# A change to a kernel

A Trainium2 kernel in raw Bass. Each change is traced through the code before it is run; then its result is given, and at the end why.

## The kernel

This version passes the check below. Parts that the changes do not touch are left out, as marked.

~~~python
from contextlib import ExitStack
import concourse.bass as bass
from concourse import mybir
F32 = mybir.dt.float32
F32R = mybir.dt.float32r
F16 = mybir.dt.float16
I32 = mybir.dt.int32
U32 = mybir.dt.uint32
ALU = mybir.AluOpType
ACT = mybir.ActivationFunctionType
AX_X = mybir.AxisListType.X
P = 128
BATCH = 2
SEQ = 4096
TOKENS = BATCH * SEQ
D = 256
DC = D // P
GROUP = 512
GT = GROUP // P
GROUPS = SEQ // GROUP
# ... lines 21 to 26 left out
    def wait_ge(self, sem, value):
        if value > self.passed.get(sem.name, 0):
            self.engine.wait_ge(sem, self.base.get(sem.name, 0) + value)
            self.passed[sem.name] = value
    def count_on(self, sem, base):
        self.base[sem.name], self.passed[sem.name] = base, 0
class Stage:
    def __init__(self, nc, ctx, sems, name):
        self.nc, self.ctx, self.sems, self.name = nc, ctx, sems, name
    def sb(self, name, shape, dtype=F32):
        return self.ctx.enter_context(self.nc.sbuf_tensor(f"{name}_sb", shape, dtype))
    def ring(self, name, n, shape, dtype=F32):
        return [self.sb(f"{name}{i}", shape, dtype) for i in range(n)]
    def ps(self, name, shape):
        return self.ctx.enter_context(self.nc.psum_tensor(name, shape, F32))
    def sem(self, name):
        return self.sems.enter_context(self.nc.semaphore(f"{self.name}_{name}"))
    def sem_ring(self, name, n):
        return [self.sem(f"{name}{i}") for i in range(n)]
# ... lines 46 to 53 left out
def merge(main, ahead):
    for _ in main:
        if ahead is not None and next(ahead, "end") == "end":
            ahead = None
    if ahead is not None:
# ... lines 59 to 68 left out
def along(main, side):
    for _ in main:
        if side is not None:
# ... lines 72 to 76 left out
class Constants(Stage):
    def __init__(self, nc, ctx, sems):
        super().__init__(nc, ctx, sems, "consts")
# ... lines 80 to 91 left out
class Fence:
    def __init__(self, nc, sems):
        self.sem = sems.enter_context(nc.semaphore("stage_end"))
# ... lines 95 to 102 left out
class LayerNorm(Stage):
    def __init__(self, nc, ctx, sems, name):
        super().__init__(nc, ctx, sems, name)
        self.stats = self.sb(f"{name}_stats", [P, GT, 6])
        self.moments = self.sb(f"{name}_moments", [P, GT, 2])
        self.rstd = self.sb(f"{name}_rstd", [P, 2, GT])
        self.s_stats = self.sem("stats")
        self.s_moments = self.sem("moments")
        self.s_eps = self.sem("eps")
        self.s_rstd = self.sem("rstd")
        self.s_normed = self.sem("normed")
def norm_statistics_vector(e, w, k, src, call):
    n = len(src)
    w.wait_ge(k.s_normed, call * n)
    for j in range(n):
        e.bn_stats(k.stats[:, j, :], src[j]).then_inc(k.s_stats, 1)
        w.wait_ge(k.s_stats, call * n + j + 1)
        e.bn_aggr(k.moments[:, j, :], k.stats[:, j, :]).then_inc(k.s_moments, 1)
def norm_rstd_gpsimd(e, w, k, consts, n, call):
    w.wait_ge(k.s_moments, (call + 1) * n)
    e.tensor_scalar(k.rstd[:, 0, 0:n], k.moments[:, 0:n, 1], LN_EPS, None, ALU.add).then_inc(k.s_eps, 1)
    w.wait_ge(k.s_eps, call + 1)
    w.wait_ge(consts.ready, CONSTS_READY)
    e.tensor_tensor(k.rstd[:, 1, 0:n], k.rstd[:, 0, 0:n], consts.minus_half[:, 0:n], ALU.pow).then_inc(k.s_rstd, 1)
def norm_shift_gpsimd(e, w, k, n, call):
    e.tensor_scalar(k.shift[:, 0, 0:n], k.moments[:, 0:n, 0], -1.0, None, ALU.mult).then_inc(k.s_shift, 1)
    w.wait_ge(k.s_shift, 2 * call + 1)
    w.wait_ge(k.s_rstd, call + 1)
    e.tensor_tensor(k.shift[:, 1, 0:n], k.shift[:, 0, 0:n], k.rstd[:, 1, 0:n], ALU.mult).then_inc(k.s_shift, 1)
def norm_apply_vector(e, w, k, src, dst, call):
    w.wait_ge(k.s_rstd, call + 1)
    for j in range(len(src)):
        e.tensor_scalar(dst[j], src[j], k.moments[:, j, 0:1], k.rstd[:, 1, j:j + 1],
                        ALU.subtract, ALU.mult).then_inc(k.s_normed, 1)
class KeysValues(Stage):
    def __init__(self, nc, ctx, sems):
        super().__init__(nc, ctx, sems, "kv")
        self.k16 = self.sb("k_low", [P, SEQ], F32R)
        self.k_hi = self.sb("k_hi", [P, SEQ], F32R)
        self.k_lo = self.sb("k_lo", [P, SEQ], F32R)
        self.v = self.sb("v_low_hi_lo", [P, SEQ // P, 3 * P], F32R)
HID_BANKS = 3
X_BUFFERS = 3
G_BUFFERS = 4
SLOTS = FFN_LAG + 1
ALL_HID = 8 * GROUPS
LN_STATS_AT = (8, 9)
LN_RSTD_AT = 10
# ... lines 151 to 158 left out
KEEPS = 5
class Layer0Weights(Stage):
    def __init__(self, nc, ctx, sems, a):
        super().__init__(nc, ctx, sems, "w0")
# ... lines 163 to 181 left out
        self.s_alpha = self.sem("alpha1_alpha2")
    def raw_room(self, room, ffn):
        self.raw_w1T = room.sb("w1T_raw", [P, DC, self.hidden])
        self.raw_w2T = room.sb("w2T_raw", [P, self.hb, D])
        self.raw_qkv = room.sb("qkv_raw", [P, 3 * DC, D])
# ... lines 187 to 192 stand in the diff
        self.wv_low = flat[:, 3 * D:4 * D].rearrange("p (c n) -> p c n", c=DC)
QKV_AT = -GROUP_LEAD
LATER_AT = QKV_AT + 9
LOW_AT = -13
M_AT = -12
# ... lines 198 to 210 left out
        for half in range(2):
# ... lines 212 to 221 left out
def weights0_vector(e, w, k, ffn, n):
    m_bank, other_bank = ffn.out_bank(1, 0), ffn.out_bank(1, 1)
# ... lines 224 to 233 left out
        for half in range(2):
# ... lines 235 to 238 left out
    if n == M_OUT_AT:
# ... lines 240 to 242 left out
        e.scalar_tensor_tensor(k.m_lo[:, :, :], both(m_bank), float(D) ** -0.5, f32(k.m_hi[:, :, :]), ALU.mult, ALU.subtract).then_inc(k.s_products, 1)
# ... lines 244 to 246 left out
    if n == VO_OUT_AT:
# ... lines 248 to 250 left out
        e.tensor_tensor(k.vo_lo[:, :, :], both(m_bank), f32(k.vo_hi[:, :, :]), ALU.subtract).then_inc(k.s_products, 1)
# ... lines 252 to 261 left out
def weights0_tensor(e, w, k, consts, ffn, n):
    m_bank, other_bank = ffn.out_bank(1, 0), ffn.out_bank(1, 1)
# ... lines 264 to 279 left out
        w.wait_ge(k.s_later, 48)
        w.wait_ge(k.s_products, 2)
        product(k.wv_low, 2 * DC, k.raw_wo)
class Ffn0(Stage):
    def __init__(self, nc, ctx, sems):
# ... lines 285 to 299 stand in the diff
        self.s_xt_16 = self.sem("xt_16")
        self.s_xt_hi = self.sem("xt_hi")
        self.s_xt_lo = self.sem("xt_lo")
        self.s_kv = self.sem("kv")
        self.s_hid = self.sem("hidden")
        self.s_gelu = self.sem("gelu")
        self.s_h_hi = self.sem("h_hi")
        self.s_h_lo = self.sem("h_lo")
        self.s_out = self.sem("out")
# ... lines 309 to 314 stand in the diff
    first = b * GROUPS
    for n in range(-GROUP_LEAD, ALL_HID + GATES_AT + 1):
        if 0 <= n < ALL_HID:
            hidden(8 * first + n)
        if 0 <= n - FFN_LAG < ALL_HID:
            out(8 * first + n - FFN_LAG)
        for g in range(GROUPS):
            if 0 <= n - 8 * g + GROUP_LEAD < GROUP_LEAD:
                load(first + g, n - 8 * g + GROUP_LEAD)
            if 0 < n - 8 * g - 7 <= GATES_AT:
# ... lines 325 to 337 stand in the diff
                    k.g_out[G % G_BUFFERS][:, :, :]).then_inc(k.s_g_saved[G % G_BUFFERS], 16)
    def after(G, s):
        if s == GATES_AT and G % 2:
            save(G - 1)
            save(G)
    ffn0_order(b, nothing, nothing, load, after, lambda n: weights0_sync(e, w, wt, a, n))
def ffn0_landings(k, b):
    n = (b + 1) * GROUPS
# ... lines 346 to 371 stand in the diff
            w.wait_ge(k.s_hid, 8 * (G - 1))
            e.tensor_tensor(k.xt_lo[G % 2][:, :], k.turn_bank[:, :], f32(k.xt_hi[G % 2][:, :]), ALU.subtract).then_inc(k.s_xt_lo, 1)
        if s == TURN1_AT + 2:
            cols = slice(G % GROUPS * GROUP, (G % GROUPS + 1) * GROUP)
            w.wait_ge(k.s_xt_hi, 2 * G + 2)
            e.tensor_tensor(kv.k_lo[:, cols], k.turn_bank[:, :], f32(kv.k_hi[:, cols]), ALU.subtract).then_inc(k.s_xt_lo, 1)
    def lower(H):
        w.wait_ge(k.s_h_hi, H + 1)
        w.wait_ge(k.s_out, H - SLOTS + 1)
        e.tensor_tensor(k.h_lo[H % SLOTS][:, :], k.hid_banks[H % HID_BANKS][:, :], f32(k.h_hi[H % SLOTS][:, :]),
                        ALU.subtract).then_inc(k.s_h_lo, 1)
# ... lines 383 to 387 left out
    def after(G, s):
        i = part(SCALE_AT, s)
        if i is not None:
# ... lines 391 to 393 left out
            w.wait_ge(k.s_g_saved[G % G_BUFFERS], 16 * (G // G_BUFFERS))
            e.tensor_tensor(k.g_out[G % G_BUFFERS][:, 2 * i:2 * i + 2, :], k.out_bank(G, i)[:, :].rearrange("p (t d) -> p t d", t=2),
                            wt.alpha2[:, :].unsqueeze(1).broadcast_to([P, 2, D]), ALU.mult).then_inc(k.s_alpha, 1)
    ffn0_order(b, hidden, nothing, load, after, lambda n: weights0_vector(e, w, wt, k, n))
def ffn0_gpsimd(e, w, k, wt, kv, consts, b):
    def keep(G):
        g = G % GROUPS
        x, blocks = k.x[G % X_BUFFERS], slice(g * GT, (g + 1) * GT)
        low, high = kv.v[:, blocks, 0:P], kv.v[:, blocks, P:2 * P]
        w.wait_ge(k.ln.s_normed, GT * (G + 1))
        w.wait_ge(k.s_kv, KEEPS * G)
        e.tensor_scalar(k.x_16[:, :, :], x[:, :, 0:P], 1.0, 0.0, ALU.mult, ALU.add).then_inc(k.s_kv, 1)
        e.tensor_scalar(high, x[:, :, P:D], 1.0, 0.0, ALU.mult, ALU.add).then_inc(k.s_kv, 1)
        w.wait_ge(k.s_kv, KEEPS * G + 1)
        e.tensor_scalar(low, k.x_16[:, :, :], 1.0, 0.0, ALU.mult, ALU.add).then_inc(k.s_kv, 1)
# ... lines 409 to 415 stand in the diff
        if s == TURN0_AT + 2:
            cols = slice(G % GROUPS * GROUP, (G % GROUPS + 1) * GROUP)
            w.wait_ge(k.s_xt_16, G + 1)
            e.tensor_scalar(kv.k16[:, cols], k.xt_16[G % 2][:, :], 1.0, 0.0, ALU.mult, ALU.add).then_inc(k.s_kv, 1)
    def after(G, s):
        if s == BIAS_AT:
            g_out = k.g_out[G % G_BUFFERS][:, :, :]
            w.wait_ge(k.s_alpha, 2 * (G + 1))
            w.wait_ge(wt.s_later, 48)
            e.tensor_tensor(g_out, g_out, wt.b2[:, :].unsqueeze(1).broadcast_to([P, GT, D]), ALU.add).then_inc(k.s_bias, 1)
    ffn0_order(b, nothing, nothing, load, after, nothing)
def ffn0_tensor(e, w, k, wt, kv, consts, b):
    def load(G, s):
        if s not in (TURN0_AT, TURN1_AT):
            return
        c, x = (TURN0_AT, TURN1_AT).index(s), k.x[G % X_BUFFERS]
        w.wait_ge(k.ln.s_normed, GT * (G + 1))
# ... lines 433 to 436 left out
        turned.then_inc(k.s_turned, 1)
    def hidden(H):
        G, f = divmod(H, 8)
        g = G % GROUPS
        cols = slice(g * GROUP, (g + 1) * GROUP)
# ... lines 442 to 450 left out
        G, block = divmod(H, 8)
# ... lines 452 to 467 left out
def ffn0_scalar(e, w, k, wt, kv, b):
    def load(G, s):
        if s == TURN0_AT + 1:
            w.wait_ge(k.s_turned, 2 * G + 1)
            w.wait_ge(k.s_kv, KEEPS * (G - 1))
# ... lines 473 to 475 left out
        if s == TURN1_AT + 1:
            g = G % GROUPS
            w.wait_ge(k.s_turned, 2 * G + 2)
            e.activation(kv.k_hi[:, g * GROUP:(g + 1) * GROUP], k.turn_bank[:, :], ACT.Copy).then_inc(k.s_xt_hi, 1)
# ... lines 480 to 493 left out
    def gate(G):
        g_out = k.g_out[G % G_BUFFERS][:, :, :]
        w.wait_ge(k.s_bias, G + 1)
        e.activation(g_out, g_out, ACT.Silu).then_inc(k.s_gate, 1)
# ... lines 498 to 503 left out
KEY_CHUNKS = SEQ // KEYS
KEY_BLOCKS = KEYS // P
TILES = SEQ // P
STEPS = TILES * KEY_CHUNKS
class Attention(Stage):
    def __init__(self, nc, ctx, sems):
        super().__init__(nc, ctx, sems, "attn")
# ... lines 511 to 514 left out
        self.q_hi = self.ring("q_hi_b", 2, [P, DC, GROUP], F32R)
        self.q_lo = self.ring("q_lo_b", 2, [P, DC, GROUP], F32R)
# ... lines 517 to 526 left out
        self.ln = LayerNorm(nc, ctx, sems, "ln1")
# ... lines 528 to 535 left out
        self.s_turned = self.sem("turned")
# ... lines 537 to 551 left out
        self.s_x = self.sem_ring("x_moved", 2)
# ... lines 553 to 558 left out
        self.s_split = self.sem("split")
        self.s_w_saved = self.sem_ring("split_saved", 2)
        self.outputs, self.q_asked = 0, 0
EXPERTS = 16
WEIGHTS = 3 * (EXPERTS + 1)
def raw_weight(a, r):
    expert, kind = divmod(r, 3)
# ... lines 566 to 571 stand in the diff
        queries(b * GROUPS, band)
    scores(first, 0)
    scores(first, 1)
    running_max(first)
    exponentials(first)
    pending = None
    for i in range(first, last + 1):
        t, c = divmod(i, KEY_CHUNKS)
        if t % TILES + GT < TILES:
# ... lines 581 to 594 left out
        if pending is not None:
            next(pending, None)
        values(i, 1)
        accumulate(i)
        if c == KEY_CHUNKS - 1:
            if pending is not None:
                finish(pending)
            pending = residual(t)
# ... lines 603 to 609 stand in the diff
        view = raw_weight(a, r)
        e.dma_start(k.w_raw[r % 2][:, :].rearrange("p (c n) -> p c n", c=view.shape[1]), view).then_inc(k.s_w_raw[r % 2], 16)
    def split_save(r):
        w.wait_ge(k.s_split, 4 * (r + 1))
# ... lines 614 to 623 stand in the diff
        w.wait_ge(k.ln.s_normed, t - 1)
        e.dma_start(x[:, :], x_dram[rows, :]).then_inc(s_x, 16)
        w.wait_ge(k.s_gated, t - 1)
        e.dma_start(k.g[t % 2][:, :], g_dram[rows, :]).then_inc(k.s_g[t % 2], 16)
        yield
        yield
        w.wait_ge(k.s_x1, t + 1)
        e.dma_start(x1_dram[rows, :], x[:, :]).then_inc(s_x, 16)
# ... lines 632 to 647 stand in the diff
        e.tensor_tensor(k.q_lo[G % 2][:, band, :], k.misc[:, :], f32(k.q_hi[G % 2][:, band, :]), ALU.subtract).then_inc(k.s_q_lo, 1)
    def running_max(i):
        t, c = divmod(i, KEY_CHUNKS)
        v = k.cols[t % 2]
        w.wait_ge(k.s_scored, 2 * (i + 1))
# ... lines 653 to 661 left out
    def turn(i, half):
# ... lines 663 to 665 left out
        e.tensor_tensor(k.pt_lo[n % 2][:, :], k.pt[n % 2][:, :], f32(k.pt_hi[n % 2][:, :]), ALU.subtract).then_inc(k.s_pt_lo, 1)
# ... lines 667 to 685 left out
    def residual(t):
# ... lines 687 to 695 left out
        e.tensor_tensor(k.yt_lo[:, :, :], k.misc[:, 0:D].rearrange("p (c q) -> p c q", c=DC), f32(k.yt_hi[:, :, :]),
                        ALU.subtract).then_inc(k.s_yt_lo, 1)
        yield
        w.wait_ge(k.s_out, t + 1)
        e.tensor_tensor(acc[:, :], k.misc[:, D:2 * D], wt.out_b[:, :], ALU.add).then_inc(k.s_biased, 1)
        yield
        w.wait_ge(k.s_x1, t + 1)
# ... lines 703 to 710 stand in the diff
        w.wait_ge(k.s_w_saved[r % 2], 32 * (r // 2))
        e.tensor_scalar(hi, raw, 1.0, 0.0, ALU.mult, ALU.add).then_inc(k.s_split, 1)
        w.wait_ge(k.s_split, 4 * r + 2 * half + 1)
        e.tensor_tensor(lo, raw, f32(hi), ALU.subtract).then_inc(k.s_split, 1)
# ... lines 715 to 722 stand in the diff
        e.tensor_tensor(acc[:, :], acc[:, :], k.g[t % 2][:, :], ALU.mult).then_inc(k.s_gated, 1)
        w.wait_ge(k.s_gated, t + 1)
        w.wait_ge(k.s_x[t % 2], 32 * n + 16)
# ... lines 726 to 731 stand in the diff
        t, c = divmod(i, KEY_CHUNKS)
        G = t // GT
        rows = slice((t % GT) * P, (t % GT + 1) * P)
        keys = slice(c * KEYS + half * BANK, c * KEYS + (half + 1) * BANK)
        out = k.scores[i % 2][:, half * BANK:(half + 1) * BANK]
# ... lines 737 to 744 left out
    def queries(G, band):
        tokens = slice((G % GROUPS) * GROUP, (G % GROUPS + 1) * GROUP)
# ... lines 747 to 756 left out
    def turn(i, half):
# ... lines 758 to 763 left out
        turned.then_inc(k.s_turned, 1)
# ... lines 765 to 797 left out
def attention_scalar(e, w, k, b):
    def exponentials(i):
# ... lines 800 to 802 left out
        w.wait_ge(k.s_turned, 2 * (i - 1))
# ... lines 804 to 807 left out
    def turn(i, half):
        n = 2 * i + half
        w.wait_ge(k.s_turned, n + 1)
# ... lines 811 to 824 left out
CHUNK = 512
CHUNKS = SEQ // CHUNK
# ... lines 827 to 831 left out
AHEAD = 2
# ... lines 833 to 835 left out
class ScanWeights(Stage):
    def __init__(self, nc, ctx, sems):
        super().__init__(nc, ctx, sems, "w1")
# ... lines 839 to 889 left out
    for half in range(2):
# ... lines 891 to 896 left out
    for half in range(2):
# ... lines 898 to 901 left out
def scan_weights_vector(e, w, k, bank, consts):
# ... lines 903 to 917 left out
    for n in range(4):
        e.tensor_copy(hi[n], raw[n]).then_inc(k.s_hi, 1)
        w.wait_ge(k.s_hi, n + 1)
        e.tensor_tensor(lo[n], raw[n], f32(hi[n]), ALU.subtract)
    w.wait_ge(k.s_select, 3)
    e.tensor_copy(k.select[:, :], k.raw_select[:, :]).then_inc(k.s_made, 1)
class Fills(Stage):
    def __init__(self, nc, ctx, sems, n):
        super().__init__(nc, ctx, sems, "fills")
# ... lines 927 to 975 left out
class Scan(Stage):
    def __init__(self, nc, ctx, sems, y_bank, decay_banks, c_bank):
        super().__init__(nc, ctx, sems, "scan")
# ... lines 979 to 1000 left out
        self.ln = LayerNorm(nc, ctx, sems, "ln_scan")
        self.ln.shift = self.sb("ln_scan_shift", [P, 2, GT])
        self.ln.s_shift = self.sem("ln_shift")
# ... lines 1004 to 1030 left out
class Helpers:
    def __init__(self):
        self.down, self.ahead = [], None
    def step(self):
# ... lines 1035 to 1037 left out
        elif self.ahead is not None and next(self.ahead, "end") == "end":
# ... lines 1039 to 1042 left out
    def end_ahead(self):
        if self.ahead is not None:
            finish(self.ahead)
            self.ahead = None
def scan_order(prepare, load_residual, load_b, broadcast_c, drive, recur, decay, read_out, add_up, keep, down):
    yield from prepare(0)
    helpers = Helpers()
    for i in range(-B_AHEAD, ITEMS + LAG + 1):
# ... lines 1051 to 1062 left out
        if 0 <= i + AHEAD < ITEMS:
            drive(i + AHEAD)
# ... lines 1065 to 1087 left out
def scan_sync(e, w, k, fills, wt, a, xn_dram, s_dram, b_dram):
    def prepare(c):
        for s in range(PREPARE_STEPS):
            if s == 0:
                if c > 0:
                    fills.wait_filled(w, "turned", c - 1, DC - 1)
                e.dma_start(k.xn[:, :, :], xn_dram[c * CHUNK:(c + 1) * CHUNK, :].rearrange("(j p) d -> p j d", p=P)).then_inc(k.s_xn, 16)
# ... lines 1095 to 1100 left out
    def rows(dram, c, pair):
        first = c * CHUNK + pair * 2 * P
        return dram[first:first + 2 * P, :].rearrange("(j p) d -> p j d", p=P)
    def load_residual(c):
        for pair in range(GT // 2):
            w.wait_ge(k.s_out[pair], 32 * c)
            e.dma_start(k.out[pair][:, :, :], rows(xn_dram, c, pair)).then_inc(k.s_out[pair], 16)
# ... lines 1108 to 1112 left out
    def down(c):
        for s in range(DOWN_STEPS):
            pair = part(PAIRS_AT, s - 2)
            if pair is not None:
# ... lines 1117 to 1123 left out
def scan_vector(e, w, k, fills, wt, consts):
    def statistics(c, half):
        w.wait_ge(k.s_xn, 16 * (c + 1))
        w.wait_ge(k.ln.s_normed, GT * c)
        for j in range(2 * half, 2 * half + 2):
            e.bn_stats(k.ln.stats[:, j, :], k.xn[:, j, :]).then_inc(k.ln.s_stats, 1)
            w.wait_ge(k.ln.s_stats, GT * c + j + 1)
            e.bn_aggr(k.ln.moments[:, j, :], k.ln.stats[:, j, :]).then_inc(k.ln.s_moments, 1)
    def turned_lower(c, ci):
# ... lines 1133 to 1135 left out
        e.tensor_tensor(k.yt_lo[:, ci, :], fills.bank("turned", c, ci), f32(k.yt_hi[:, ci, :]),
                        ALU.subtract).then_inc(fills.emptied("turned", c, ci), 1)
# ... lines 1138 to 1148 left out
    def c_lower(c):
        s = k.cc[c % 2]
        w.wait_ge(k.s_bc_hi, c + 1)
        e.tensor_tensor(s[STATES:P, :], fills.bank("bc", c, 1)[STATES:P, :], f32(s[STATES:P, :]),
                        ALU.subtract).then_inc(fills.emptied("bc", c, 1), 1)
    def prepare(c):
        for s in range(PREPARE_STEPS):
# ... lines 1156 to 1158 left out
            if half is not None:
                statistics(c, half)
            if ci is not None:
# ... lines 1162 to 1193 left out
    def down(c):
        for s in range(DOWN_STEPS):
# ... lines 1196 to 1198 left out
            if pair is not None:
# ... lines 1200 to 1202 left out
def scan_gpsimd(e, w, k, fills, wt, consts):
    A, B, C, X = (t[:, :] for t in k.temp)
    def u_lower(c):
        w.wait_ge(k.s_u_hi, c + 1)
        e.tensor_tensor(k.u_lo[:, :], k.u[c % 2][:, :], f32(k.u_hi[:, :]), ALU.subtract).then_inc(k.s_u_lo, 1)
# ... lines 1208 to 1210 left out
    def lost(c):
# ... lines 1212 to 1215 left out
        e.tensor_tensor(A, A, B, ALU.subtract).then_inc(k.s_soft, 1)
# ... lines 1217 to 1227 left out
    def prepare(c):
        for s in range(PREPARE_STEPS):
            if c == 0 and s == 0:
                scan_weights_gpsimd(e, w, wt)
            if s == STATISTICS_AT[1] + 1:
                norm_rstd_gpsimd(e, w, k.ln, consts, GT, c)
                norm_shift_gpsimd(e, w, k.ln, GT, c)
# ... lines 1235 to 1256 left out
    def gated_lower(c):
        w.wait_ge(k.s_g_hi, c + 1)
        e.tensor_tensor(k.u_lo[:, :], X, f32(k.u_hi[:, :]), ALU.subtract).then_inc(k.s_g_lo, 1)
# ... lines 1260 to 1267 left out
def scan_tensor(e, w, k, fills, wt, consts):
    def turned(c, ci):
        w.wait_ge(k.ln.s_normed, GT * (c + 1))
# ... lines 1271 to 1299 left out
    def prepare(c):
        for s in range(PREPARE_STEPS):
# ... lines 1302 to 1304 left out
            if ci is not None:
# ... lines 1306 to 1357 left out
    def down(c):
        for s in range(DOWN_STEPS):
# ... lines 1360 to 1362 left out
            if pair is not None:
# ... lines 1364 to 1366 left out
def scan_scalar(e, w, k, fills, wt):
    A, B, C, X = (t[:, :] for t in k.temp)
    def apply(c, half):
        w.wait_ge(k.ln.s_shift, 2 * c + 2)
        w.wait_ge(k.s_xn, 16 * (c + 1))
        for j in range(2 * half, 2 * half + 2):
            e.activation(k.xn[:, j, :], k.xn[:, j, :], ACT.Identity, bias=k.ln.shift[:, 1, j:j + 1],
                         scale=k.ln.rstd[:, 1, j:j + 1]).then_inc(k.ln.s_normed, 1)
# ... lines 1375 to 1435 left out
    def prepare(c):
        for s in range(PREPARE_STEPS):
# ... lines 1438 to 1440 left out
            if half is not None:
                apply(c, half)
            if ci is not None:
# ... lines 1444 to 1535 left out
class Experts(Stage):
    def __init__(self, nc, ctx, sems):
        super().__init__(nc, ctx, sems, "moe")
# ... lines 1539 to 1543 left out
        with ExitStack() as blocks:
            room = Stage(nc, blocks, sems, "blocks")
# ... lines 1546 to 1549 left out
            with ExitStack() as tmp:
                room = Stage(nc, tmp, sems, "chosen")
                self.scores = room.sb("moe_scores", [P, LISTS, SEQ // P])
                with ExitStack() as inner:
                    self.shared_room(Stage(nc, inner, sems, "shared"))
                with ExitStack() as inner:
                    self.choose_room(Stage(nc, inner, sems, "choose"))
            with ExitStack() as tmp:
                room = Stage(nc, tmp, sems, "experts")
                self.w_hi = room.ring("expert_hi", 4, [P, 1024], F32R)
                self.w_lo = room.ring("expert_lo", 4, [P, 1024], F32R)
        self.s_x = self.sem_ring("x_landed", 2)
        self.s_gather = self.sem_ring("gathered", 2)
        self.s_saved = self.sem_ring("saved", 2)
# ... lines 1564 to 1581 left out
    def shared_room(self, room):
        self.gate_raw = room.sb("gate_raw", [P, DC, EXPERTS])
        self.gate_hi = room.sb("gate_hi", [P, DC, EXPERTS], F32R)
        self.gate_lo = room.sb("gate_lo", [P, DC, EXPERTS], F32R)
        self.logits = room.ring("logits", 2, [P, GT, EXPERTS])
        self.small = room.ring("softmax_small", 2, [P, 2, GT])
        self.ws_hi = room.ring("shared_hi", 3, [P, 1024], F32R)
        self.ws_lo = room.ring("shared_lo", 3, [P, 1024], F32R)
    def choose_room(self, room):
        full = [P, LISTS, TILES]
        self.group, self.below = room.sb("group", [P, P]), room.sb("below", [P, P])
        self.lists = room.sb("lists", full)
        self.bits, self.trial, self.step = (room.sb(name, [P, 1], I32) for name in ("bits", "trial", "step"))
        self.count, self.need, self.tie, self.value = (room.sb(name, [P, 1]) for name in ("count", "need", "tie", "value"))
        self.room, self.offset = room.sb("room", [P, 1]), room.sb("offset", [P, 1])
        self.above, self.equal, self.rank, self.tmp = (room.sb(name, full) for name in ("above", "equal", "rank", "tmp"))
        self.row_i, self.iota_i = room.sb("row_i", [P, BATCH * TILES], I32), room.sb("iota_i", [P, COLS32], I32)
        self.row_f, self.iota_f = room.sb("row_f", [P, BATCH * TILES]), room.sb("iota_f", [P, COLS32])
        self.left = room.ring("onehot_left", 2, [P, TILES, 2 * ROWS16])
# ... lines 1601 to 1624 left out
def moe_sync(e, w, k, fills, a, pace, xn_dram, acc_dram, list_dram, w_dram, last):
    def load(q):
        if q >= 2:
            fills.wait_filled(w, "moe_turned", q - 2, DC - 1)
        e.dma_start(k.x[q % 2][:, :, :], xn_dram[q * GROUP:(q + 1) * GROUP, :].rearrange("(j p) d -> p j d", p=P)).then_inc(k.s_x[q % 2], 16)
    def prepare():
        e.dma_start(k.gate_raw[:, :, :], a["gateT"].rearrange("(c p) n -> p c n", p=P)).then_inc(k.s_gate_raw, 16)
        load(0)
        for kind in range(3):
            for half, slot in enumerate((k.ws_hi[kind], k.ws_lo[kind])):
                e.dma_start(f32(slot[:, :]), w_dram[half][3 * EXPERTS + kind]).then_inc(k.s_ws[kind], 16)
            yield
    def keep(q, pair):
        fills.wait_emptied(w, "moe_down", q, 2 * pair)
        fills.wait_emptied(w, "moe_down", q, 2 * pair + 1)
        rows = acc_dram[q * GROUP + pair * 2 * P:q * GROUP + (pair + 1) * 2 * P, :]
        e.dma_start(rows.rearrange("(j p) d -> p j d", p=P), k.out[pair][:, :, :]).then_inc(k.s_saved[pair], 16)
    def shared(q, s):
# ... lines 1643 to 1645 left out
        if pair is not None:
# ... lines 1647 to 1659 left out
    def fetch(r):
# ... lines 1661 to 1665 left out
        for half, slot in enumerate((k.w_hi[r % 4], k.w_lo[r % 4])):
            e.dma_start(f32(slot[:, :]), w_dram[half][r]).then_inc(k.s_w[r % 4], 16)
    def routed(q, s):
        expert, b = divmod(q - ALL_GROUPS, BATCH)
        kind = part(FETCH_AT, s)
        if b == 0 and kind is not None:
            fetch(3 * expert + kind)
    yield from moe_order(pace, prepare(), shared, choose(), routed, last)
def moe_landings(k):
    each = 16 * ALL_GROUPS
    return [(k.s_x[0], each // 2), (k.s_x[1], each // 2), (k.s_saved[0], each), (k.s_saved[1], each),
# ... lines 1677 to 1701 left out
def moe_scalar(e, w, k, fills, pace, last):
# ... lines 1703 to 1716 left out
    def scores(q):
        lg, sm = k.logits[q % 2], k.small[q % 2]
        b, tile = divmod(q * GT, TILES)
# ... lines 1720 to 1744 left out
    def choose():
        yield
        for half in range(2):
            fills.wait_filled(w, "by_list", half)
            e.activation(flat(k.equal)[:, half * BANK:(half + 1) * BANK], fills.bank("by_list", half), ACT.Copy).then_inc(fills.emptied("by_list", half), 1)
        for half in range(2):
# ... lines 1751 to 1759 left out
        for half in range(2):
            back(half, "row", k.above)
        yield
        for half in range(2):
# ... lines 1764 to 1781 left out
    def block(q, s):
        c, f, h = part(TURN_AT, s - 1), part(GATE_AT, s - 1), part(UP_AT, s - 2)
        if c is not None:
            turn(q, c)
        if f is not None:
# ... lines 1787 to 1789 left out
        if h is not None:
            upper(q, h)
    def shared(q, s):
# ... lines 1793 to 1798 left out
        if j is not None:
            keep(q, j)
    def routed(q, s):
        block(q, s)
        j = part(DOWN_AT, s - 1)
        if j is not None:
            weigh(q, j)
    yield from moe_order(pace, prepare_steps(), shared, choose(), routed, last)
def moe_gpsimd(e, w, k, fills, consts, pace, xn_dram, acc_dram, last):
    def gate_weights():
# ... lines 1809 to 1811 left out
        e.tensor_tensor(k.gate_lo[:, :, :], k.gate_raw[:, :, :], f32(k.gate_hi[:, :, :]), ALU.subtract).then_inc(k.s_gate_w, 1)
    def lower(q, f):
# ... lines 1814 to 1816 left out
        e.tensor_tensor(k.h_lo[:, f, :], k.g[f][:, :], f32(k.h_hi[:, f, :]), ALU.subtract).then_inc(k.s_h_lo, 1)
    def choose():
# ... lines 1819 to 1829 left out
        e.iota(k.row_i[:, :], [[P, BATCH * TILES]], base=0, channel_multiplier=1).then_inc(k.s_made, 1)
        e.iota(k.iota_i[:, :], [[1, COLS32]], base=0, channel_multiplier=0).then_inc(k.s_made, 1)
        yield from no_steps(CHOOSE_STEPS - 3 - 2 * LISTS)
        over_tiles = lambda ap: ap.unsqueeze(2).broadcast_to([P, TILES, ROWS16])
        for l in range(LISTS):
# ... lines 1835 to 1839 left out
            e.tensor_tensor(A[:, :, 0:ROWS16], hot, over_tiles(k.row_f[:, b * TILES:(b + 1) * TILES]), ALU.mult).then_inc(k.s_hot, 1)
# ... lines 1841 to 1848 left out
    def gather(x, j):
# ... lines 1850 to 1855 left out
        e.indirect_dma_start(k.x[x % 2][:, j, :], None, xn_dram,
# ... lines 1857 to 1866 left out
    def shared(q, s):
# ... lines 1868 to 1870 left out
        if h is not None:
            lower(q, h)
    def routed(q, s):
# ... lines 1874 to 1876 left out
        if h is not None:
            lower(q, h)
        if j is not None:
            scatter(q, j)
    yield from moe_order(pace, prepare_steps(), shared, choose(), routed, last)
def moe_vector(e, w, k, fills, consts, pace, last):
    def turn(q, c):
# ... lines 1884 to 1886 left out
        e.tensor_tensor(k.xt_lo[q % 2][:, c, :], fills.bank("moe_turned", q, c), f32(k.xt_hi[q % 2][:, c, :]),
                        ALU.subtract).then_inc(fills.emptied("moe_turned", q, c), 1)
# ... lines 1889 to 1900 left out
    def choose():
        A, E, T, R = (flat(t) for t in (k.above, k.equal, k.tmp, k.rank))
# ... lines 1903 to 1941 left out
        fills.wait_filled(w, "before", "equal")
        fills.wait_emptied(w, "need")
        e.scalar_tensor_tensor(k.room[:, :], fills.bank("before", "equal")[:, 0:1], -1.0, k.need[:, :],
                               ALU.mult, ALU.add).then_inc(fills.emptied("before", "equal"), 1)
        fills.wait_emptied(w, "before", "equal")
        w.wait_ge(k.s_pick, PICK_RANKS + 4)
        e.scalar_tensor_tensor(T, R, k.room[:, :], E, ALU.is_le, ALU.mult).then_inc(k.s_pick, 1)
# ... lines 1949 to 1952 left out
        e.tensor_scalar(T, A, -2.0 * SEQ, 2.0 * SEQ - 1.0, ALU.mult, ALU.add).then_inc(k.s_pick, 1)
        yield
        fills.wait_filled(w, "before", "above")
        e.tensor_copy(k.offset[:, :], fills.bank("before", "above")[:, 0:1]).then_inc(fills.emptied("before", "above"), 1)
        fills.wait_emptied(w, "before", "above")
        w.wait_ge(k.s_pick, PICK_RANKS + 8)
        e.scalar_tensor_tensor(T, R, k.offset[:, :], T, ALU.add, ALU.add).then_inc(k.s_pick, 1)
        at, slot, half = PICK_SLOTS, A.bitcast(I32), R.bitcast(I32)
# ... lines 1961 to 1972 left out
        for half in range(2):
            fills.wait_emptied(w, "row", half)
            fills.wait_emptied(w, "col", half)
        over_tiles = lambda ap, n: ap.unsqueeze(2).broadcast_to([P, TILES, n])
        over_cols = lambda ap, n: ap.unsqueeze(1).broadcast_to([P, TILES, n])
        for l in range(LISTS):
# ... lines 1979 to 1982 left out
            e.tensor_tensor(hot, over_tiles(k.above[:, l, :], ROWS16), over_cols(k.iota_f[:, 0:ROWS16], ROWS16), ALU.is_equal).then_inc(k.s_pick, 1)
# ... lines 1984 to 1990 left out
    def block(q, s):
        c, f = part(TURN_AT, s - 2), part(UP_AT, s - 1)
        if c is not None:
            turn(q, c)
        if f is not None:
# ... lines 1996 to 2003 left out
def moe_tensor(e, w, k, fills, consts, pace):
    def turn(q, c):
        x = q - ALL_GROUPS
        if x < 0:
            w.wait_ge(k.s_x[q % 2], 16 * (q // 2 + 1))
# ... lines 2009 to 2059 left out
    def block(q, s):
        c, g, f, j = part(TURN_AT, s), part(GATE_AT, s), part(UP_AT, s), part(DOWN_AT, s)
        if c is not None:
            turn(q, c)
        if g is not None:
            up(q, 0, "moe_gate", g)
        if f is not None:
            up(q, 1, "moe_up", f)
        if j is not None:
# ... lines 2069 to 2077 left out
        for half in range(2):
# ... lines 2079 to 2083 left out
    def choose():
        w.wait_ge(k.s_scores, ALL_GROUPS)
        for half in range(2):
# ... lines 2087 to 2106 left out
        from_counts(k.below, ends, "before", "equal")
        yield
        w.wait_ge(k.s_pick, PICK_RANKS + 7)
        from_counts(k.below, ends, "before", "above")
# ... lines 2111 to 2117 left out
        for l in range(LISTS):
# ... lines 2119 to 2123 left out
            for t in range(TILES):
                last = e.matmul(bank[0:2 * ROWS16, 0:COLS32], k.left[l % 2][:, t, :], k.right(l)[:, t, :],
                                start=(t == 0), stop=(t == TILES - 1))
# ... lines 2127 to 2135 left out
class Combine(Stage):
    def __init__(self, nc, ctx, sems, attn):
        super().__init__(nc, ctx, sems, "combine")
# ... lines 2139 to 2141 left out
        used = [(attn.s_recip, BATCH * TILES), (attn.s_xn, 16 * BATCH * TILES), (attn.s_x[0], 16 * BATCH * TILES),
                (attn.s_x[1], 16 * BATCH * TILES), (attn.s_g[0], 8 * BATCH * TILES), (attn.s_g[1], 8 * BATCH * TILES)]
        steps = BATCH * STEPS
        used += [(attn.s_chunk_max, steps), (attn.s_max, steps), (attn.s_exp, steps), (attn.s_scaled, steps), (attn.s_acc, steps),
                 (attn.s_sum, steps), (attn.s_scored, 2 * steps), (attn.s_turned, 2 * steps)]
        self.bases = used
        sems = [sem for sem, _ in used]
        self.s_landed, self.s_saved = sems[0:5], sems[5:10]
        self.s_silu, self.s_pool, self.s_vector = sems[10:13]
# ... lines 2151 to 2153 left out
def final_rows(dram, g):
    rows = dram[g * GROUP:(g + 1) * GROUP, :]
# ... lines 2156 to 2169 left out
def last_order(begin, first, second, end):
    begin()
    for g in range(ALL_GROUPS):
        if g == LAST:
            yield from no_steps(DOWN_STEPS)
        first(g)
# ... lines 2176 to 2179 left out
def combine_sync(e, w, k, scan, moe, x1_dram, s_dram, moe_dram, out_dram):
    def load(g):
# ... lines 2182 to 2185 left out
        e.dma_start(k.x[n][:, :, :], final_rows(x1_dram, g)).then_inc(k.s_landed[n], 16)
# ... lines 2187 to 2199 left out
    def first(g):
# ... lines 2201 to 2210 left out
    yield from last_order(begin, first, second, end)
def combine_scalar(e, w, k):
    def first(g):
# ... lines 2214 to 2216 left out
    yield from last_order(lambda: combine_bases(w, k), first, nothing, nothing)
def product(e, w, k, g, s_done, before):
# ... lines 2219 to 2222 left out
def add_residual(e, w, k, g, s_done, before):
    x, m = k.x[g % FINAL_SLOTS][:, :, :], k.m[g % FINAL_SLOTS][:, :, :]
    w.wait_ge(s_done, 2 * before + 1)
    e.tensor_tensor(x, x, m, ALU.add).then_inc(s_done, 1)
def combine_gpsimd(e, w, k):
    def first(g):
# ... lines 2229 to 2234 left out
    yield from last_order(lambda: combine_bases(w, k), first, second, nothing)
def combine_vector(e, w, k, fills, scan):
# ... lines 2237 to 2244 left out
    def first(g):
# ... lines 2246 to 2252 left out
    yield from last_order(lambda: combine_bases(w, k), first, second, nothing)
# ... lines 2254 to 2264 left out
def two_layers(nc, a, out_dram):
    scratch = lambda name, shape: nc.dram_tensor(name, shape, F32, kind="Internal").ap()
    g_dram = scratch("g_scratch", [TOKENS, D])
    x1_dram = scratch("x1_scratch", [TOKENS, D])
    xn_dram = scratch("xn1_scratch", [TOKENS, D])
# ... lines 2270 to 2273 left out
    w_dram = [scratch(f"w_{half}_scratch", [WEIGHTS, P, 1024]) for half in ("hi", "lo")]
    with ExitStack() as ctx:
        consts = Constants(nc, ctx, ctx)
        fence = Fence(nc, ctx)
        with ExitStack() as stage:
            kv = KeysValues(nc, stage, ctx)
            w0 = Layer0Weights(nc, stage, ctx, a)
# ... lines 2281 to 2286 stand in the diff
            w1 = ScanWeights(nc, stage, ctx)
            room = Stage(nc, stage, ctx, "layer1")
            y_bank = room.ps("y_bank", [P, BANK])
            decay_banks = [room.ps(f"decay_bank{i}", [P, CHUNK]) for i in range(DECAY_BANKS)]
            c_bank = room.ps("c_pair", [P, PAIR, CHUNK])
# ... lines 2292 to 2294 left out
            combine = Combine(nc, stage, ctx, attn)
        def tensor(e):
            w, pace = Waits(e), Pace()
            for b in range(BATCH):
                ffn0_tensor(e, w, ffn, w0, kv, consts, b)
                fence.compute(e, w, 1 + 2 * b)
                attention_tensor(e, w, attn, w0, kv, consts, b)
                fence.compute(e, w, 2 + 2 * b)
            layer1_steps(scan_tensor(e, w, scan, fills, w1, consts), moe_tensor(e, w, moe, fills, consts, pace), pace)
        def scalar(e):
            w, pace = Waits(e), Pace()
            for b in range(BATCH):
                ffn0_scalar(e, w, ffn, w0, kv, b)
                fence.compute(e, w, 1 + 2 * b)
                attention_scalar(e, w, attn, b)
                fence.compute(e, w, 2 + 2 * b)
            layer1_steps(scan_scalar(e, w, scan, fills, w1), moe_scalar(e, w, moe, fills, pace, combine_scalar(e, w, combine)), pace)
        def vector(e):
            w, pace = Waits(e), Pace()
# ... lines 2314 to 2320 stand in the diff
            w, pace = Waits(e), Pace()
            constants_gpsimd(e, w, consts)
# ... lines 2323 to 2329 stand in the diff
        def sync(e):
            w, pace = Waits(e), Pace()
# ... lines 2332 to 2338 stand in the diff
            layer1_steps(scan_sync(e, w, scan, fills, w1, a, xn_dram, s_dram, b_dram), experts, pace)
            for sem, value in scan_weights_landings(w1) + scan_landings(scan) + moe_landings(moe):
                w.wait_ge(sem, value)
            e.drain()
        block = ctx.enter_context(nc.Block())
# ... lines 2344 to 2348 left out
def kernel(**inputs):
# ... lines 2350 to 2398 left out
    return out.reshape(BATCH, SEQ, D)
~~~

## The check

Each version is built for the chip and then run in the instruction-level simulator with its race detector on. The run must end, and the outputs must be finite and agree with the reference within bounds. A version can fail by a data race, a semaphore race, a deadlock, NaN or inf, wrong values, a read of memory that it has not written, or a refusal by the build. The simulator fills memory that was never written with NaN and refuses most reads of bytes that still belong to an earlier tile.

## Change 1, to the kernel above

~~~diff
--- before.py
+++ after.py
@@ -187,6 +187,7 @@
         self.raw_wo = room.sb("wo_raw", [P, DC, D])
         self.low = room.sb("low_band", [P, 3 * DC, P], F16)
         self.raw_w1 = ffn.g_out[0:2]
+    def late_raw(self, ffn):
         flat = ffn.g_out[2][:, :, :].rearrange("p a b -> p (a b)")
         self.wk = flat[:, 0:DC * D].rearrange("p (c n) -> p c n", c=DC)
         self.wq_low = flat[:, 2 * D:3 * D].rearrange("p (c n) -> p c n", c=DC)
@@ -285,15 +286,13 @@
         super().__init__(nc, ctx, sems, "ffn")
         self.banks = [self.ps(f"ffn_bank{i}", [P, BANK]) for i in range(8)]
         self.turn_bank, self.hid_banks, self.out_banks = self.banks[0], self.banks[1:4], self.banks[4:8]
-        self.x = self.ring("x_b", X_BUFFERS, [P, GT, D])
         self.xt_hi = self.ring("xt_hi_b", 2, [P, GROUP], F32R)
         self.xt_lo = self.ring("xt_lo_b", 2, [P, GROUP], F32R)
         self.xt_16 = self.ring("xt_16_b", 2, [P, GROUP], F16)
         self.x_16 = self.sb("x_16_b", [P, GT, P], F16)
-        self.g_out = self.ring("g_out_b", G_BUFFERS, [P, GT, D])
+        self.g_out = self.ring("g_out_b", 2, [P, GT, D])
         self.h_hi = self.ring("h_hi_b", SLOTS, [P, GROUP], F32R)
         self.h_lo = self.ring("h_lo_b", SLOTS, [P, GROUP], F32R)
-        self.ln = LayerNorm(nc, ctx, sems, "ln0")
         self.s_x = self.sem_ring("x_landed", X_BUFFERS)
         self.s_g_saved = self.sem_ring("g_saved", G_BUFFERS)
         self.s_turned = self.sem("turned")
@@ -309,6 +308,12 @@
         self.s_alpha = self.sem("alpha")
         self.s_bias = self.sem("bias")
         self.s_gate = self.sem("gate")
+    def late_room(self, nc, ctx, sems):
+        room = Stage(nc, ctx, sems, "ffn_late")
+        self.above = room.sb("below_x_b", [P, 192])
+        self.x = room.ring("x_b", X_BUFFERS, [P, GT, D])
+        self.g_out += room.ring("g_late_b", G_BUFFERS - 2, [P, GT, D])
+        self.ln = LayerNorm(nc, ctx, sems, "ln0")
     def out_bank(self, G, i):
         return self.out_banks[2 * (G % 2) + i]
 def ffn0_order(b, hidden, out, load, after, begin):
@@ -325,13 +330,31 @@
                 after(first + g, n - 8 * g - 7)
         if b == 0:
             begin(n)
+NEXT_GROUP = GROUPS
+AHEAD_LOAD, AHEAD_STATS, AHEAD_APPLY = SEQ // P - 4, SEQ // P - 3, SEQ // P - 2
+def ffn0_load(e, w, k, x_dram, G):
+    w.wait_ge(k.s_turned, 2 * (G - X_BUFFERS + 1))
+    w.wait_ge(k.s_kv, KEEPS * (G - X_BUFFERS + 1))
+    e.dma_start(k.x[G % X_BUFFERS][:, :, :], x_dram[G * GROUP:(G + 1) * GROUP, :].rearrange("(j p) d -> p j d", p=P)).then_inc(k.s_x[G % X_BUFFERS], 16)
+def ffn0_statistics(e, w, k, G, half):
+    x = k.x[G % X_BUFFERS]
+    w.wait_ge(k.s_x[G % X_BUFFERS], 16 * (G // X_BUFFERS + 1))
+    w.wait_ge(k.ln.s_normed, GT * G)
+    for j in (2 * half, 2 * half + 1):
+        e.bn_stats(k.ln.stats[:, j, :], x[:, j, :]).then_inc(k.ln.s_stats, 1)
+        w.wait_ge(k.ln.s_stats, GT * G + j + 1)
+        e.bn_aggr(k.ln.moments[:, j, :], k.ln.stats[:, j, :]).then_inc(k.ln.s_moments, 1)
+def ffn0_apply(e, w, k, G, half):
+    x = k.x[G % X_BUFFERS]
+    w.wait_ge(k.ln.s_rstd, G + 1)
+    for j in (2 * half, 2 * half + 1):
+        e.tensor_scalar(x[:, j, :], x[:, j, :], k.ln.moments[:, j, 0:1], k.ln.rstd[:, 1, j:j + 1],
+                        ALU.subtract, ALU.mult).then_inc(k.ln.s_normed, 1)
 def ffn0_sync(e, w, k, wt, a, b, g_dram):
     x_dram = a["x"]
     def load(G, s):
-        if s == 0:
-            w.wait_ge(k.s_turned, 2 * (G - X_BUFFERS + 1))
-            w.wait_ge(k.s_kv, KEEPS * (G - X_BUFFERS + 1))
-            e.dma_start(k.x[G % X_BUFFERS][:, :, :], x_dram[G * GROUP:(G + 1) * GROUP, :].rearrange("(j p) d -> p j d", p=P)).then_inc(k.s_x[G % X_BUFFERS], 16)
+        if s == 0 and G != NEXT_GROUP:
+            ffn0_load(e, w, k, x_dram, G)
     def save(G):
         w.wait_ge(k.s_gate, G + 1)
         e.dma_start(g_dram[G * GROUP:(G + 1) * GROUP, :].rearrange("(j p) d -> p j d", p=P),
@@ -346,26 +369,12 @@
     return [(sem, 16 * len(range(i, n, X_BUFFERS))) for i, sem in enumerate(k.s_x)] + [
         (sem, 16 * n // G_BUFFERS) for sem in k.s_g_saved]
 def ffn0_vector(e, w, k, wt, kv, b):
-    def statistics(G, half):
-        x = k.x[G % X_BUFFERS]
-        w.wait_ge(k.s_x[G % X_BUFFERS], 16 * (G // X_BUFFERS + 1))
-        w.wait_ge(k.ln.s_normed, GT * G)
-        for j in (2 * half, 2 * half + 1):
-            e.bn_stats(k.ln.stats[:, j, :], x[:, j, :]).then_inc(k.ln.s_stats, 1)
-            w.wait_ge(k.ln.s_stats, GT * G + j + 1)
-            e.bn_aggr(k.ln.moments[:, j, :], k.ln.stats[:, j, :]).then_inc(k.ln.s_moments, 1)
-    def apply(G, half):
-        x = k.x[G % X_BUFFERS]
-        w.wait_ge(k.ln.s_rstd, G + 1)
-        for j in (2 * half, 2 * half + 1):
-            e.tensor_scalar(x[:, j, :], x[:, j, :], k.ln.moments[:, j, 0:1], k.ln.rstd[:, 1, j:j + 1],
-                            ALU.subtract, ALU.mult).then_inc(k.ln.s_normed, 1)
     def load(G, s):
         first, half = part(LN_STATS_AT, s), part(LN_APPLY_AT, s)
-        if first is not None:
-            statistics(G, first)
-        if half is not None:
-            apply(G, half)
+        if first is not None and G != NEXT_GROUP:
+            ffn0_statistics(e, w, k, G, first)
+        if half is not None and G != NEXT_GROUP:
+            ffn0_apply(e, w, k, G, half)
         if s == TURN0_AT + 2:
             w.wait_ge(k.s_xt_16, G + 1)
             w.wait_ge(k.s_xt_hi, 2 * G + 1)
@@ -409,7 +418,7 @@
         w.wait_ge(k.s_kv, KEEPS * G + 2)
         e.tensor_tensor(kv.v[:, blocks, 2 * P:3 * P], x[:, :, P:D], f32(high), ALU.subtract).then_inc(k.s_kv, 1)
     def load(G, s):
-        if s == LN_RSTD_AT:
+        if s == LN_RSTD_AT and G != NEXT_GROUP:
             norm_rstd_gpsimd(e, w, k.ln, consts, GT, G)
         if s == KEEP_AT:
             keep(G)
@@ -566,6 +575,9 @@
     name = ("WgT", "WuT", "WdT")[kind]
     ap = a[name][expert] if expert < EXPERTS else a[("Ws_gT", "Ws_uT", "Ws_dT")[kind]]
     return ap.rearrange("(c p) n -> p c n", p=P)
+def weight_beside(t):
+    r = t - t // TILES
+    return r if t % TILES < TILES - 1 and r < WEIGHTS else None
 def attention_order(b, scores, running_max, exponentials, turn, values, accumulate, queries, residual):
     first, last = b * STEPS, (b + 1) * STEPS - 1
     for band in range(DC):
@@ -603,7 +615,7 @@
     finish(pending)
 def nothing(*_):
     return None
-def attention_sync(e, w, k, b, a, g_dram, x1_dram, xn_dram, w_dram):
+def attention_sync(e, w, k, ffn, b, a, g_dram, x1_dram, xn_dram, w_dram):
     x_dram = a["x"]
     def split_load(r):
         w.wait_ge(k.s_split, 4 * (r - 1))
@@ -614,10 +626,11 @@
         e.dma_start(w_dram[0][r], f32(k.w_hi[r % 2][:, :])).then_inc(k.s_w_saved[r % 2], 16)
         e.dma_start(w_dram[1][r], f32(k.w_lo[r % 2][:, :])).then_inc(k.s_w_saved[r % 2], 16)
     def residual(t):
-        if t % TILES and t <= WEIGHTS:
-            split_save(t - 1)
-        if t < WEIGHTS:
-            split_load(t)
+        before, beside = weight_beside(t - 1) if t else None, weight_beside(t)
+        if before is not None:
+            split_save(before)
+        if beside is not None:
+            split_load(beside)
         rows = slice(t * P, (t + 1) * P)
         x, s_x, n = k.x[t % 2], k.s_x[t % 2], t // 2
         w.wait_ge(s_x, 32 * n)
@@ -632,16 +645,16 @@
         yield
         w.wait_ge(k.ln.s_normed, t + 1)
         e.dma_start(xn_dram[rows, :], k.xn[:, :]).then_inc(k.s_xn, 16)
+        if t == AHEAD_LOAD:
+            ffn0_load(e, w, ffn, a["x"], NEXT_GROUP)
     attention_order(b, nothing, nothing, nothing, nothing, nothing, nothing, nothing, residual)
-    if (b + 1) * TILES <= WEIGHTS:
-        split_save((b + 1) * TILES - 1)
 def attention_landings(k, b):
     n = (b + 1) * TILES
-    saved = min(n, WEIGHTS)
+    saved = min(n - (b + 1), WEIGHTS)
     return [(k.s_x[0], 16 * n), (k.s_x[1], 16 * n), (k.s_g[0], 16 * n // 2),
             (k.s_g[1], 16 * n // 2), (k.s_xn, 16 * n)] + [
         (sem, 32 * len(range(i, saved, 2))) for i, sem in enumerate(k.s_w_saved)]
-def attention_vector(e, w, k, wt, b):
+def attention_vector(e, w, k, ffn, wt, b):
     def queries(G, band):
         w.wait_ge(k.s_q_hi, DC * G + band + 1)
         w.wait_ge(k.s_scored, 8 * GT * (G - 1))
@@ -703,8 +716,13 @@
         norm_statistics_vector(e, w, k.ln, [x[:, :]], t)
         w.wait_ge(k.s_xn, 16 * t)
         norm_apply_vector(e, w, k.ln, [x[:, :]], [k.xn[:, :]], t)
+        for half in range(2):
+            if t == AHEAD_STATS:
+                ffn0_statistics(e, w, ffn, NEXT_GROUP, half)
+            if t == AHEAD_APPLY:
+                ffn0_apply(e, w, ffn, NEXT_GROUP, half)
     attention_order(b, nothing, running_max, nothing, turn, nothing, accumulate, queries, residual)
-def attention_gpsimd(e, w, k, consts, b):
+def attention_gpsimd(e, w, k, ffn, consts, b):
     def split(r, half):
         raw, hi, lo = (t[r % 2][:, half * BANK:(half + 1) * BANK] for t in (k.w_raw, k.w_hi, k.w_lo))
         w.wait_ge(k.s_w_raw[r % 2], 16 * (r // 2 + 1))
@@ -715,8 +733,9 @@
     def residual(t):
         acc, x, n = k.acc[t % 2], k.x[t % 2], t // 2
         yield
-        for half in range(2 if t < WEIGHTS else 0):
-            split(t, half)
+        r = weight_beside(t)
+        for half in range(0 if r is None else 2):
+            split(r, half)
         yield
         w.wait_ge(k.s_biased, t + 1)
         w.wait_ge(k.s_g[t % 2], 16 * (n + 1))
@@ -726,6 +745,8 @@
         e.tensor_tensor(x[:, :], x[:, :], acc[:, :], ALU.add).then_inc(k.s_x1, 1)
         yield
         norm_rstd_gpsimd(e, w, k.ln, consts, 1, t)
+        if t == AHEAD_STATS:
+            norm_rstd_gpsimd(e, w, ffn.ln, consts, GT, NEXT_GROUP)
     attention_order(b, nothing, nothing, nothing, nothing, nothing, nothing, nothing, residual)
 def attention_tensor(e, w, k, wt, kv, consts, b):
     def scores(i, half):
@@ -2281,6 +2302,8 @@
             with ExitStack() as half:
                 ffn = Ffn0(nc, half, ctx)
                 w0.raw_room(Stage(nc, half, ctx, "w0_raw"), ffn)
+                ffn.late_room(nc, half, ctx)
+                w0.late_raw(ffn)
             with ExitStack() as half:
                 attn = Attention(nc, half, ctx)
         with ExitStack() as stage:
@@ -2314,7 +2337,7 @@
             for b in range(BATCH):
                 ffn0_vector(e, w, ffn, w0, kv, b)
                 fence.compute(e, w, 1 + 2 * b)
-                attention_vector(e, w, attn, w0, b)
+                attention_vector(e, w, attn, ffn, w0, b)
                 fence.compute(e, w, 2 + 2 * b)
             layer1_steps(scan_vector(e, w, scan, fills, w1, consts), moe_vector(e, w, moe, fills, consts, pace, combine_vector(e, w, combine, fills, scan)), pace)
         def gpsimd(e):
@@ -2323,7 +2346,7 @@
             for b in range(BATCH):
                 ffn0_gpsimd(e, w, ffn, w0, kv, consts, b)
                 fence.compute(e, w, 1 + 2 * b)
-                attention_gpsimd(e, w, attn, consts, b)
+                attention_gpsimd(e, w, attn, ffn, consts, b)
                 fence.compute(e, w, 2 + 2 * b)
             experts = moe_gpsimd(e, w, moe, fills, consts, pace, xn_dram, acc_dram, combine_gpsimd(e, w, combine))
             layer1_steps(scan_gpsimd(e, w, scan, fills, w1, consts), experts, pace)
@@ -2332,7 +2355,7 @@
             for b in range(BATCH):
                 ffn0_sync(e, w, ffn, w0, a, b, g_dram)
                 fence.queue(e, w, 1 + 2 * b, ffn0_landings(ffn, b) + weights0_landings(w0))
-                attention_sync(e, w, attn, b, a, g_dram, x1_dram, xn_dram, w_dram)
+                attention_sync(e, w, attn, ffn, b, a, g_dram, x1_dram, xn_dram, w_dram)
                 fence.queue(e, w, 2 + 2 * b, attention_landings(attn, b))
             last = combine_sync(e, w, combine, scan, moe, x1_dram, s_dram, acc_dram, out_dram)
             experts = moe_sync(e, w, moe, fills, a, pace, xn_dram, acc_dram, list_dram, w_dram, last)
~~~

### Trace

1. The diff, in order.
   - `raw_room` is cut in two. `late_raw` makes the views `wk`, `wq_low`, `wv_low` in `g_out[2]`.
   - `Ffn0.__init__` loses `x` and `ln` and keeps two `g_out` tiles.
   - `late_room` adds a 192-column pad, the three `x` tiles, two more `g_out` tiles and `ln`.
   - Load, statistics and apply become the functions `ffn0_load`, `ffn0_statistics`, `ffn0_apply`. The stage's own loops skip group 8 for load, statistics, rstd and apply.
   - `weight_beside` renumbers the expert weights. It is used in the sync and GpSimd residuals and in the landings.
   - Attention on sync, Vector and GpSimd takes `ffn` and runs group 8's load, statistics, rstd and apply at tiles 28, 29, 29 and 30.
   - `two_layers` calls `late_room`, then `late_raw`, and passes `ffn`.

2. Names before use. `raw_room` takes `ffn.g_out[0:2]`, and both tiles exist from `Ffn0.__init__`. The slice is a copy, so the later `self.g_out += room.ring(...)` does not alter `raw_w1`. `late_raw` takes `ffn.g_out[2]` after `late_room` has made it. `wv_low` at unchanged line 193 falls inside `late_raw`, where `flat` is local. The printed body of `Ffn0.__init__` names neither `x` nor `ln`. Positional arguments agree: `attention_vector(e, w, attn, ffn, w0, b)` meets `(e, w, k, ffn, wt, b)`; sync and GpSimd match likewise.

3. When does group 8 run? Tile numbers are global: b=0 has t=0..31, b=1 has 32..63. `AHEAD_LOAD` = 32-4 = 28, then 29 and 30, so each fires once, in batch 0. In batch 1 `first` = 8, so `load(first + g, ...)` meets G=8 and skips exactly the four moved pieces. `KEEP_AT` and the turns still run for 8. The moved work is done once, neither twice nor never.

4. Load of x[8]. Slot 8 % 3 = 2. `ffn0_load` waits `s_turned` >= 2*(8-3+1) = 12 and `s_kv` >= 5*6 = 30. Slot 2's last user was G=5, whose turns end at 12 and whose keep is over by 30, so the readers are finished. Batch 0's landings ask slot 2 for groups 2 and 5, which is 32, before the new load is issued on the same queue. The reader wants 16*(8//3+1) = 48, reached only by the full third increment of 16; the Trainium skill's DMA page says only the full increment means the data has landed. Batch 1's landings count 2, 5, 8, 11, 14, which is 80. No two loads of that slot are in flight together, since G=11 waits `s_turned` >= 18, after group 8's turns.

5. Statistics, rstd and apply by numbers.
   - `ffn0_statistics` waits `ln.s_normed` >= 32, met by eight groups in batch 0. That covers the old readers of `moments` on Vector, and through `s_rstd` >= 8 the GpSimd read as well.
   - For j=0..3, `s_stats` goes to 33..36. Each `bn_aggr` waits its own `bn_stats`, so the same-engine read-after-write that the Vector page warns of is guarded.
   - GpSimd waits `s_moments` >= 36, adds eps, waits `s_eps` >= 9, then sets `s_rstd` to 9. Vector waits `s_rstd` >= 9 and raises `s_normed` to 36.
   - In batch 1, group 9's statistics wait for 36; TensorE and `keep(8)` wait `4 * 9` = 36. Every count continues unbroken.

6. Can the three engines deadlock? Sync issues the load after tile 28's `xn` save, which waits attention's `ln.s_normed` >= 29 from Vector's tile 28. Vector at tile 29 first finishes attention's statistics and `norm_apply_vector`, then waits for the load. GpSimd at tile 29 runs attention's rstd first, which lets that apply go, then waits for the 36 moments. Vector's tile 30 apply needs only that rstd. Each wait points to something issued earlier, so no cycle forms. The swapped order, with ffn rstd ahead of attention's, would have closed one; the code places it after.

7. Operands. `x[:, j, :]` is [128, 256] fp32 in SBUF. `moments[:, j, 0:1]` and `rstd[:, 1, j:j+1]` are both fp32 [P, 1] scalars. `consts.minus_half[:, 0:n]` is taken with n = 4, as batch 0 takes it, and has been waited for. All start at partition 0, so the quadrant rule is not touched. GpSimd's new work is in SBUF only.

8. Weight numbering. t=0..30 gives r=0..30; t=31 gives None; t=32 gives 31; t=51 gives 50; t=52 gives 51, which is not below 51, so None. All 51 appear once, in order. `split_save(30)` comes at t=31; at t=32 `weight_beside(31)` is None; t=33 saves 31; t=52 saves 50. Is a save lost now that the trailing block is gone? No: each loaded r has a following tile in its own batch.

9. Weight semaphores. `split_load(31)` waits `s_split` >= 120, and batch 0 leaves 124. `split(31, 0)` waits `s_w_raw[1]` >= 256: odd r = 1..29 are 15 loads, and this makes 16. It waits `s_w_saved[1]` >= 480, which is 15 saves of 32. Landings: b=0 gives min(31, 51) = 31, b=1 gives min(62, 51) = 51. Slots 0 and 1 get 16 and 15 saves in batch 0, matching `range(i, 31, 2)`. `split_save(31)` waits 128, reached by tile 32's four increments. This closes.

10. Where do x[2] and `ln` of the ffn lie while attention runs? `Ffn0` and `Attention` are opened in successive `half` stacks, so they share addresses. From t=28 until batch 1's keep of group 8, x[2] must not lie under any attention tile, and `ln` likewise. The order now is early tiles, raw weights, pad, x[0], x[1], x[2], late g, `ln`. So only x[2] onward must clear attention's top: 768 + 8192 bytes past the raw weights.

11. The sizes that settle it are partly left out (among them `FFN_LAG`, lines 517 to 526 and 553 to 558). The printed ffn tiles before the pad total, without `h`: xt 8 KiB, 16-bit tiles 3 KiB, g 8 KiB, raw tiles about 25 KiB if `hidden` is 1024, plus 4 KiB per slot of `h`. Attention shows 16 KiB of q, and several tiles whose shapes are not printed. A clash cannot be derived from the printed lines. The pad named `below_x_b` moves x[2] up by 768 bytes.

12. Space for the ffn half grows by 192 * 4 = 768 bytes per partition; the total cannot be formed. Elsewhere attention now overlays different ffn tiles, but both batches' switches stand behind `fence.compute` and `fence.queue` with landings. The raw weights and the `g_out[2]` views serve only `begin(n)` at b=0, so their overlay after the fence does no harm.

13. Weighing. Every semaphore count, slot and loop end closes. The riskiest new access is the load into x[2] during attention: its own history closes at `w.wait_ge(k.s_turned, 2 * (G - X_BUFFERS + 1))` and the `s_kv` wait, and its placement rests on `late_room`. Were x[2] not clear of attention's top, an attention tile would be overwritten by an unordered DMA, which would likely be met as a race. A refusal for 768 more bytes is less likely. The forecast is that the version passes.

Verdict before the run: it passes the check (chance of passing: 77 in 100).

### Result

The version passed the check. It also gave the right result on a Trainium2 chip.

## Why change 1 passed

A near version deadlocked:

~~~text
DeadlockException: Deadlock detected!
simulate(): machine quiescent with 41 timeline(s) still parked — deadlock:
  core 0 I-188: parked on SemWait { wait: SyncWait { sync_type: semaphore, id: 136, ant_name: Some("ln0_normed"), wait_mode: sem_ge_imm, wait_value: Some(12), wait_reg: None }, receive_overhead_ns: 29 }
~~~

From that version to this one (the hunks that bear on the fault; 3 others are left out):

~~~diff
--- before.py
+++ after.py
@@ -331,5 +331,5 @@
         if b == 0:
             begin(n)
-AHEAD = GROUPS
+NEXT_GROUP = GROUPS
 AHEAD_LOAD, AHEAD_STATS, AHEAD_APPLY = SEQ // P - 4, SEQ // P - 3, SEQ // P - 2
 def ffn0_load(e, w, k, x_dram, G):
@@ -354,5 +354,5 @@
     x_dram = a["x"]
     def load(G, s):
-        if s == 0 and G != AHEAD:
+        if s == 0 and G != NEXT_GROUP:
             ffn0_load(e, w, k, x_dram, G)
     def save(G):
@@ -372,7 +372,7 @@
     def load(G, s):
         first, half = part(LN_STATS_AT, s), part(LN_APPLY_AT, s)
-        if first is not None and G != AHEAD:
+        if first is not None and G != NEXT_GROUP:
             ffn0_statistics(e, w, k, G, first)
-        if half is not None and G != AHEAD:
+        if half is not None and G != NEXT_GROUP:
             ffn0_apply(e, w, k, G, half)
         if s == TURN0_AT + 2:
@@ -419,5 +419,5 @@
         e.tensor_tensor(kv.v[:, blocks, 2 * P:3 * P], x[:, :, P:D], f32(high), ALU.subtract).then_inc(k.s_kv, 1)
     def load(G, s):
-        if s == LN_RSTD_AT and G != AHEAD:
+        if s == LN_RSTD_AT and G != NEXT_GROUP:
             norm_rstd_gpsimd(e, w, k.ln, consts, GT, G)
         if s == KEEP_AT:
@@ -643,11 +647,9 @@
         e.dma_start(xn_dram[rows, :], k.xn[:, :]).then_inc(k.s_xn, 16)
         if t == AHEAD_LOAD:
-            ffn0_load(e, w, ffn, a["x"], AHEAD)
+            ffn0_load(e, w, ffn, a["x"], NEXT_GROUP)
     attention_order(b, nothing, nothing, nothing, nothing, nothing, nothing, nothing, residual)
-    if (b + 1) * TILES <= WEIGHTS:
-        split_save((b + 1) * TILES - 1)
 def attention_landings(k, b):
     n = (b + 1) * TILES
-    saved = min(n, WEIGHTS)
+    saved = min(n - (b + 1), WEIGHTS)
     return [(k.s_x[0], 16 * n), (k.s_x[1], 16 * n), (k.s_g[0], 16 * n // 2),
             (k.s_g[1], 16 * n // 2), (k.s_xn, 16 * n)] + [
@@ -717,7 +719,7 @@
         for half in range(2):
             if t == AHEAD_STATS:
-                ffn0_statistics(e, w, ffn, AHEAD, half)
+                ffn0_statistics(e, w, ffn, NEXT_GROUP, half)
             if t == AHEAD_APPLY:
-                ffn0_apply(e, w, ffn, AHEAD, half)
+                ffn0_apply(e, w, ffn, NEXT_GROUP, half)
     attention_order(b, nothing, running_max, nothing, turn, nothing, accumulate, queries, residual)
 def attention_gpsimd(e, w, k, ffn, consts, b):
@@ -744,5 +747,5 @@
         norm_rstd_gpsimd(e, w, k.ln, consts, 1, t)
         if t == AHEAD_STATS:
-            norm_rstd_gpsimd(e, w, ffn.ln, consts, GT, AHEAD)
+            norm_rstd_gpsimd(e, w, ffn.ln, consts, GT, NEXT_GROUP)
     attention_order(b, nothing, nothing, nothing, nothing, nothing, nothing, nothing, residual)
 def attention_tensor(e, w, k, wt, kv, consts, b):
~~~

The place that could most easily break is the constant that says which group the feed-forward stage skips. All four moved pieces test it: load, statistics, rstd and apply. They must skip group 8, the group that attention prepares at tiles 28 to 30.

The line that keeps this right is `NEXT_GROUP = GROUPS`, a name that no other printed line binds. The near version wrote `AHEAD = GROUPS`, but the scan section later in the same file has `AHEAD = 2`. Python reads a global when the function body runs, so at build time `G != AHEAD` meant `G != 2`. `AHEAD_LOAD` and its partners are separate names and kept their values.

Group 2 therefore got no load, statistics, rstd or apply in batch 0. Groups 0 and 1 bring `ln.s_normed` to 8. The turns and `keep` of group 2 wait `GT * (G + 1)` = 12, and the statistics of group 3 wait `GT * G` = 12. The message's wait on `ln0_normed` for 12 fits the turns and `keep` of group 2 and does not name the engine. The increments that were missing would have come from attention, which stands behind the stage that was waiting.

The deciding rule, late binding of a module name, is Python's; the printed code and the diff show the two bindings.

The trace in hindsight. The forecast was right, but the trace never tested whether a new module name is bound again later. Step 2 covers names before use and step 3 takes the skipped group as 8 without asking; that assumption holds only because of `NEXT_GROUP`.

One clause is false: step 1 says that `weight_beside` is used in the landings, but `attention_landings` makes its own count, `saved = min(n - (b + 1), WEIGHTS)`. Nothing later rests on that clause, since step 9 counts with this line. Steps 4, 5, 8 and 9 recount correctly: 12 and 30 for the load, 48 for its landing, 36 for the statistics, all 51 weights once, 256 and 480 for weight 31.

Steps 10 to 12 rest on left-out sizes. The pass settles for the simulator that x[2] and `ln` are not disturbed under attention and that 768 more bytes fit; the chip's right result supports the same.

To carry over. When a change adds a module-level constant that functions read while the kernel is built, search the whole file for a later binding of that name, and recompute each comparison with the last value bound.
